# A change to a kernel

A Trainium2 kernel in raw Bass. Each change is traced through the code before it is run; then its result is given, and at the end why.

## The inputs

From the reference program:

~~~python
kernel_name = 'mk_adj_preln_d1_adj_r2_c5be2c'
_drawn_inputs = setup_inputs
def setup_inputs(seed: int=0):
    np.random.seed(seed)
    _w = jnp.asarray
    def _rec_inputs():
        import jax
        import jax.numpy as jnp
        _gk = jax.random.key(seed)
        x = -0.0005146 + 1 * jax.random.normal(jax.random.fold_in(_gk, 1), (8, 1024, 128), jnp.float32)
        _w = (1.0 + jnp.arange(1024, dtype=jnp.float32)) ** (-0.5)
        _w = _w / _w.mean()
        _pij = jnp.clip(0.015625 * _w[:, None] * _w[None, :], 0.0, 1.0)
        _a = jax.random.uniform(jax.random.fold_in(_gk, 2), (8, 1024, 1024)) < _pij
        adj = _a.astype(jnp.int32)
        return (x, adj)
    x, adj = _rec_inputs()
    def _L0_gnn_setup():
        import jax, jax.numpy as jnp
        import numpy as np
        B, N, C, OUT, S = (4, 1024, 128, 128, 25)
        DENSITY = 0.008
        key = jax.random.key(seed)
        kA, kX, kW = jax.random.split(key, 3)
        A = jax.random.bernoulli(kA, DENSITY, (B, N, N)).astype(jnp.int32)
        X = jax.random.normal(kX, (B, N, C), dtype=jnp.float32)
        W = jax.random.normal(kW, (2 * C, OUT), dtype=jnp.float32) * np.float32(1.0 / np.sqrt(2 * C))
        b = jnp.zeros((OUT,), dtype=jnp.float32)
        return {'A': A, 'X': X, 'W': W, 'b': b}
    _L0_gnn_all = _L0_gnn_setup()
    _L0_gnn_in = {k: v for k, v in _L0_gnn_all.items() if k in ('W', 'b')}
    del _L0_gnn_all
    return {'x': x, 'adj': adj, 'L0_gnn_W': _L0_gnn_in['W'], 'L0_gnn_b': _L0_gnn_in['b']}
def setup_inputs(seed=0):
    import zlib
    import numpy as np
    out = dict(_drawn_inputs(seed))
    spreads = {'L0_gnn_b': (0.0, 0.1)}
    factors = {}
    for name, (base, spread) in spreads.items():
        noise = np.random.default_rng([zlib.crc32(name.encode()), seed]).standard_normal(out[name].shape)
        drawn = base * np.exp(spread * noise) if base else spread * noise
        out[name] = jnp.asarray(drawn.astype(out[name].dtype))
    for name, factor in factors.items():
        out[name] = (out[name] * factor).astype(out[name].dtype)
    return out
~~~

## The kernel

This version passes the check below.

~~~python
from contextlib import ExitStack
import concourse.bass as bass
from concourse import mybir
F32 = mybir.dt.float32
F16 = mybir.dt.float16
BF16 = mybir.dt.bfloat16
I32 = mybir.dt.int32
ALU = mybir.AluOpType
ACT = mybir.ActivationFunctionType
AX = mybir.AxisListType
P = 128
NEIGHBOURS = 25
BASE = 4
EPS = 1e-5
SCALE = 4096.0
BIG = 128.0
def build(nc, x, adj, W, b, out):
    B, N, C = x.shape
    K = N // P
    ROWS = 512
    Q = ROWS // P
    GROUPS = B * N // ROWS
    PER_BATCH = N // ROWS
    UNROLL = 2 * PER_BATCH
    ITERS = GROUPS // UNROLL
    PAIRS = K // 2
    HALF = K // 2
    PART = P // 4
    USES = BASE * PAIRS
    READ = USES - 2
    def spread_over(first, last):
        return [[k for k in range(K) if use == first + k * (last - first + 1) // K] for use in range(USES)]
    LATE_WITH, RANK_WITH = spread_over(5, 8), spread_over(10, 13)
    LATE_HOT_USES, COUNT_USE = (10, 11), 9
    PAST_USES = (6, 7, 8, 9)
    MASK_USES = (4, 9)
    STATS_USES, MOMENTS_USE, SPREAD_USE, GAIN_USE = (4, 5), 6, 7, 8
    CHAINS, LINK = 4, 2
    SKEWS = 16 * (2 * CHAINS - 1)
    TURNS = K // 2
    FIRST_RING = 2 * TURNS + K
    RING = 2 * K + TURNS
    LATE_AT, RANK_AT, TURN_AT = 0, K, 2 * K
    assert C == P and K == 8 and PER_BATCH == 2 and BASE == 4
    assert RING % 2 == 0 and FIRST_RING % 2 == 0
    adj_v = adj.rearrange("b (h p q) j -> (b h) p (q j)", p=P, q=Q)
    xres_v = x.rearrange("b (h p q) c -> (b h) p (q c)", p=P, q=Q)
    out_v = out.rearrange("b (h p q) c -> (b h) p (q c)", p=P, q=Q)
    x_v = x.rearrange("b (p k) c -> b p (k c)", k=K)
    with ExitStack() as ctx:
        def sb(name, shape, dt):
            return ctx.enter_context(nc.sbuf_tensor(name, shape, dt))
        def psum(name, shape, dt):
            return ctx.enter_context(nc.psum_tensor(name, shape, dt))
        def sem(name):
            return ctx.enter_context(nc.semaphore(name))
        ones = sb("ones", [P, P], BF16)
        eye = sb("eye", [P, P], BF16)
        eye32 = sb("eye32", [P, P], F32)
        upto = sb("upto", [P, P], BF16)
        before = sb("before", [P, P], BF16)
        rank_w = sb("rank_w", [P, P], BF16)
        minus_w = sb("minus_w", [P, P], BF16)
        numbers = sb("numbers", [P, 32], F32)
        numbers_i = sb("numbers_i", [P, 32], I32)
        half_w = sb("half_w", [P, P], BF16)
        half_ones = sb("half_ones", [P, P], BF16)
        late_bias = sb("late_bias", [P, K], F32)
        late_bias_i = sb("late_bias_i", [P, K], I32)
        bias_late = sb("bias_late", [P, 1], F32)
        bias_cut = sb("bias_cut", [P, 1], F32)
        bias_big = sb("bias_big", [P, 1], F32)
        bias_eps = sb("bias_eps", [P, 1], F32)
        bias_in = sb("bias_in", [3, C], F32)
        bias_part = sb("bias_part", [3, 3, C], BF16)
        bias_rest = sb("bias_rest", [3, 2, C], F32)
        bias_sum = sb("bias_sum", [3, 3, C], BF16)
        bias_parts = sb("bias_parts", [3, Q * C], BF16)
        w_in = sb("w_in", [P, 2, C], F32)
        w_scaled = sb("w_scaled", [P, 2, C], F32)
        adj_in = sb("adj_in", [P, 2, Q * N], I32)
        mask = sb("mask", [P, Q, N], BF16)
        mask_t = sb("mask_t", [P, K, ROWS], BF16)
        lower = sb("lower", [P, ROWS], F16)
        prefix = sb("prefix", [P, K, ROWS], F16)
        past = sb("past", [P, K, ROWS], BF16)
        rank = sb("rank", [P, 2, K, ROWS], BF16)
        late = sb("late", [P, K, ROWS], BF16)
        late_skew = sb("late_skew", [P, K, ROWS], BF16)
        late_rank = sb("late_rank", [P, K, ROWS], BF16)
        late_most = sb("late_most", [P, 1], F32)
        late_other = sb("late_other", [1, CHAINS], F32)
        late_rounds = sb("late_rounds", [P, 2], I32)
        hot = sb("hot", [P, 3, K, ROWS], F16)
        late_hot = sb("late_hot", [P, K, ROWS], F16)
        x_in = sb("x_in", [P, K, C], F32)
        stats = sb("stats", [P, K, 6], F32)
        moments = sb("moments", [P, K, 2], F32)
        held = sb("held", [P, 4], F32)
        spread = sb("spread", [P, K], F32)
        gain = sb("gain", [P, K], F32)
        h32 = sb("h32", [P, K, C], F32)
        h_hi = sb("h_hi", [P, 2, K, C], F16)
        h_lo = sb("h_lo", [P, 2, K, C], F16)
        hi_skew = sb("hi_skew", [P, 2, K, C], F16)
        lo_skew = sb("lo_skew", [P, 2, K, C], F16)
        h_t = sb("h_t", [P, 2, PER_BATCH, Q, P], F32)
        best = sb("best", [P, 2, 2, 2, ROWS], F32)
        agg_t = sb("agg_t", [P, ROWS], F32)
        xres = sb("xres", [P, 2, Q * C], F32)
        picked = [psum(f"picked{s}", [P, 2, ROWS], F32) for s in range(2)]
        ring = [psum(f"ring{s}", [P, ROWS], F32) for s in range(2)]
        ring16 = [r[:, :].bitcast(BF16).rearrange("p (k r) -> p k r", k=2) for r in ring]
        side = psum("side", [P, ROWS], F32)
        final = psum("final", [P, ROWS], F32)
        adj_loaded = [sem(f"adj_loaded{s}") for s in range(2)]
        xres_loaded = [sem(f"xres_loaded{s}") for s in range(2)]
        stored = [sem(f"stored{s}") for s in range(2)]
        x_loaded = sem("x_loaded")
        weights_loaded = sem("weights_loaded")
        bias_step = sem("bias_step")
        basics_made = sem("basics_made")
        consts_made = sem("consts_made")
        mask_made = sem("mask_made")
        ring_written = sem("ring_written")
        lower_written = sem("lower_written")
        lowered = sem("lowered")
        past_made = sem("past_made")
        ring_read = sem("ring_read")
        prefix_step = sem("prefix_step")
        late_made = sem("late_made")
        late_skewed = sem("late_skewed")
        h_skewed = sem("h_skewed")
        count_written = sem("count_written")
        late_reduced = sem("late_reduced")
        rounds_known = sem("rounds_known")
        hot_made = sem("hot_made")
        picked_written = sem("picked_written")
        picked_copied = sem("picked_copied")
        picked_read = sem("picked_read")
        late_hot_made = [sem(f"late_hot_made{s}") for s in range(2)]
        late_written = [sem(f"late_written{s}") for s in range(2)]
        late_read = [sem(f"late_read{s}") for s in range(2)]
        fold_step = sem("fold_step")
        agg_made = sem("agg_made")
        final_written = sem("final_written")
        result_made = sem("result_made")
        stats_made = sem("stats_made")
        moments_made = sem("moments_made")
        spread_made = sem("spread_made")
        gain_made = sem("gain_made")
        centred = sem("centred")
        normed_made = sem("normed_made")
        h_made = sem("h_made")
        lo_made = sem("lo_made")
        h_written = sem("h_written")
        h_turned = sem("h_turned")
        block = ctx.enter_context(nc.Block())
        def over_groups(eng, step):
            with eng.Fori(0, ITERS - 1) as it:
                for u in range(UNROLL):
                    step(it, u)
            for u in range(UNROLL):
                step(ITERS - 1, u)
        def g_of(it, u):
            return it * UNROLL + u
        def batch_of(it, u):
            return it * (UNROLL // PER_BATCH) + u // PER_BATCH
        def at_end(it, u, ahead):
            return isinstance(it, int) and it * UNROLL + u + ahead >= GROUPS
        def ring_of(it, u):
            skipped = TURNS if at_end(it, u, 1) else 0
            return (it * UNROLL + u) * RING + FIRST_RING - skipped
        def class_sums(eng, engine, g):
            eng.wait_ge(lowered, g + 1)
            for k in range(K):
                if k:
                    eng.wait_ge(prefix_step, g * K + k)
                first = lower[:, :] if k == 0 else prefix[:, k - 1, :]
                engine.tensor_tensor(prefix[:, k, :], first, mask_t[:, k, :], ALU.add).then_inc(prefix_step, 1)
        @block.sync
        def _(sp):
            def load_adj(g, slot):
                sp.dma_start(adj_in[:, slot, :], adj_v[g]).then_inc(adj_loaded[slot], 16)
            def load_xres(g, slot):
                sp.dma_start(xres[:, slot, :], xres_v[g]).then_inc(xres_loaded[slot], 16)
            def load_x(batch):
                sp.dma_start(x_in[:, :, :].rearrange("p k c -> p (k c)"), x_v[batch]).then_inc(x_loaded, 16)
            def skew(dst, src, signal):
                for r in range(CHAINS):
                    turn = LINK * r
                    sp.dma_start(dst[r::CHAINS, turn:K, :], src[r::CHAINS, 0:K - turn, :]).then_inc(signal, 16)
                    if r:
                        sp.dma_start(dst[r::CHAINS, 0:turn, :], src[r::CHAINS, K - turn:K, :]).then_inc(signal, 16)
            def skew_late(g):
                sp.wait_ge(late_made, PAIRS * (g + 1))
                skew(late_skew, late, late_skewed)
            def skew_h(batch, slot):
                sp.wait_ge(h_made, 2 * batch + 2)
                skew(hi_skew[:, slot], h_hi[:, slot], h_skewed)
                sp.wait_ge(lo_made, batch + 1)
                skew(lo_skew[:, slot], h_lo[:, slot], h_skewed)
            load_adj(0, 0)
            load_x(0)
            load_adj(1, 1)
            sp.dma_start(w_in[:, :, :], W.rearrange("(s p) n -> p s n", p=P)).then_inc(weights_loaded, 16)
            for i in range(3):
                sp.dma_start(bias_in[i:i + 1, :], b.rearrange("(a n) -> a n", a=1)).then_inc(weights_loaded, 16)
            load_xres(0, 0)
            for g in (0, 1):
                sp.wait_ge(mask_made, Q * (g + 1))
                load_adj(g + 2, g)
            skew_h(0, 0)
            skew_late(0)
            def step(it, u):
                g = g_of(it, u)
                if not at_end(it, u, 1):
                    sp.wait_ge(result_made, g + 1)
                    load_xres(g + 1, (u + 1) % 2)
                if u % PER_BATCH == 0 and not at_end(it, u, PER_BATCH):
                    sp.wait_ge(normed_made, batch_of(it, u) + 1)
                    load_x(batch_of(it, u) + 1)
                if not at_end(it, u, 1):
                    skew_late(g + 1)
                    if u % PER_BATCH == PER_BATCH - 1:
                        skew_h(batch_of(it, u + 1), ((u + 1) // PER_BATCH) % 2)
                sp.wait_ge(result_made, g + 2)
                sp.dma_start(out_v[g], xres[:, u % 2, :]).then_inc(stored[u % 2], 16)
                sp.wait_ge(stored[u % 2], 16 * (it * (UNROLL // 2) + u // 2 + 1))
                if not at_end(it, u, 4):
                    load_adj(g + 4, u % 2)
            over_groups(sp, step)
        @block.gpsimd
        def _(pool):
            nc.gpsimd.memset(ones[:, :], 1.0).then_inc(basics_made, 1)
            nc.gpsimd.memset(eye32[:, :], 1.0).then_inc(basics_made, 1)
            nc.gpsimd.iota(numbers_i[:, :], pattern=[[1, 32]], base=0, channel_multiplier=0).then_inc(basics_made, 1)
            nc.gpsimd.iota(late_bias_i[:, :], pattern=[[0, CHAINS], [P, LINK]], base=1, channel_multiplier=1).then_inc(basics_made, 1)
            nc.gpsimd.memset(half_ones[:, :], 0.5).then_inc(basics_made, 1)
            nc.gpsimd.memset(bias_cut[:, :], -float(NEIGHBOURS)).then_inc(basics_made, 1)
            nc.gpsimd.memset(bias_big[:, :], -BIG).then_inc(basics_made, 1)
            nc.gpsimd.memset(bias_eps[:, :], EPS).then_inc(basics_made, 1)
            nc.gpsimd.memset(bias_late[:, :], -(BASE + 0.5)).then_inc(basics_made, 1)
            pool.wait_ge(basics_made, 9)
            line = dict(pattern=[[1, P]], channel_multiplier=-1, fill=0.0)
            nc.gpsimd.affine_select(out=eye[:, :], in_=ones[:, :], compare_op=ALU.is_equal, base=0, **line).then_inc(basics_made, 1)
            nc.gpsimd.affine_select(out=upto[:, :], in_=ones[:, :], compare_op=ALU.is_ge, base=0, **line).then_inc(basics_made, 1)
            nc.gpsimd.affine_select(out=before[:, :], in_=ones[:, :], compare_op=ALU.is_gt, base=0, **line).then_inc(basics_made, 1)
            nc.gpsimd.affine_select(out=eye32[:, :], in_=eye32[:, :], compare_op=ALU.is_equal, base=0, **line).then_inc(basics_made, 1)
            def low_part(batch, slot):
                pool.wait_ge(h_made, 2 * batch + 2)
                nc.gpsimd.tensor_tensor(h_lo[:, slot, :, :], h32[:, :, :], h_hi[:, slot, :, :], ALU.subtract).then_inc(lo_made, 1)
            def normalize(batch):
                pool.wait_ge(gain_made, 2 * batch + 2)
                mean = moments[:, :, 0:1].to_broadcast([P, K, C])
                nc.gpsimd.tensor_tensor(h32[:, :, :], x_in[:, :, :], mean, ALU.subtract).then_inc(centred, 1)
                pool.wait_ge(centred, batch + 1)
                scale = gain[:, :].unsqueeze(2).to_broadcast([P, K, C])
                nc.gpsimd.tensor_tensor(h32[:, :, :], h32[:, :, :], scale, ALU.mult).then_inc(normed_made, 1)
            normalize(0)
            low_part(0, 0)
            def step(it, u):
                g = g_of(it, u)
                if not at_end(it, u, 1):
                    class_sums(pool, nc.gpsimd, g + 1)
                if not at_end(it, u, 1):
                    if u % PER_BATCH == PER_BATCH - 1:
                        normalize(batch_of(it, u + 1))
                        low_part(batch_of(it, u + 1), ((u + 1) // PER_BATCH) % 2)
            over_groups(pool, step)
        @block.scalar
        def _(act):
            act.wait_ge(basics_made, 10)
            def turned_mask(at, n):
                act.wait_ge(ring_written, at + n + 1)
                nc.scalar.activation(mask_t[:, 2 * n:2 * n + 2, :], ring16[n % 2], ACT.Abs).then_inc(ring_read, 1)
            def make_mask(q, slot, loaded, turned):
                act.wait_ge(adj_loaded[slot], loaded)
                act.wait_ge(ring_written, turned)
                nc.scalar.activation(mask[:, q, :], adj_in[:, slot, q * N:(q + 1) * N], ACT.Sign).then_inc(mask_made, 1)
            def stage(at, k, dst, bias):
                act.wait_ge(ring_written, at + k + 1)
                nc.scalar.activation(dst[:, k, :], ring[k % 2][:, :], ACT.Relu, bias=bias).then_inc(ring_read, 1)
            def copy_lower(g):
                act.wait_ge(lower_written, g + 1)
                nc.scalar.copy(lower[:, :], side[:, :]).then_inc(lowered, 1)
            def find_past(g, p):
                act.wait_ge(prefix_step, g * K + 2 * p + 2)
                nc.scalar.activation(past[:, 2 * p:2 * p + 2, :], prefix[:, 2 * p:2 * p + 2, :], ACT.Relu,
                                     bias=bias_cut[:, 0:1]).then_inc(past_made, 1)
            def find_late(p, s, ranked):
                act.wait_ge(ring_read, ranked)
                nc.scalar.activation(late[:, 2 * p:2 * p + 2, :], rank[:, s, 2 * p:2 * p + 2, :], ACT.Sign,
                                     bias=bias_late[:, 0:1]).then_inc(late_made, 1)
            def spreads(batch):
                act.wait_ge(moments_made, K * batch + K)
                nc.scalar.activation(spread[:, :], moments[:, :, 1], ACT.Sqrt, bias=bias_eps[:, 0:1]).then_inc(spread_made, 1)
            def relu_parts(batch, slot):
                act.wait_ge(normed_made, batch + 1)
                nc.scalar.activation(h_hi[:, slot, :, :], h32[:, :, :], ACT.Relu).then_inc(h_made, 1)
                act.wait_ge(h_made, 2 * batch + 1)
                nc.scalar.activation(h32[:, :, :], h32[:, :, :], ACT.Relu).then_inc(h_made, 1)
            def turned_h(batch, slot):
                dst = h_t[:, slot, :, :, :].rearrange("c h q (a n) -> c n q h a", n=2)
                for n, bank in enumerate((side, final)):
                    act.wait_ge(h_written, 2 * batch + n + 1)
                    nc.scalar.copy(dst[:, n, :, :, :],
                                   bank[:, :].rearrange("c (q h a) -> c q h a", q=Q, h=PER_BATCH)).then_inc(h_turned, 1)
            def first_maxima(g, s, half):
                act.wait_ge(picked_written, g * USES + s + 1)
                nc.scalar.copy(best[:, half, s, :, :], picked[s][:, :, :]).then_inc(picked_copied, 1)
            for n in range(TURNS):
                turned_mask(0, n)
            copy_lower(0)
            for p in range(PAIRS):
                find_past(0, p)
            spreads(0)
            relu_parts(0, 0)
            for k in range(K):
                stage(TURNS, k, rank[:, 0], bias_big[:, 0:1])
            turned_h(0, 0)
            find_late(0, 0, FIRST_RING - TURNS)
            act.wait_ge(consts_made, 5)
            for s in range(2):
                first_maxima(0, s, 0)
            for p in range(1, PAIRS):
                find_late(p, 0, FIRST_RING - TURNS)
            for n in range(TURNS):
                turned_mask(FIRST_RING - TURNS, n)
            def step(it, u):
                g = g_of(it, u)
                at = ring_of(it, u)
                more = not at_end(it, u, 1)
                new_batch = more and u % PER_BATCH == PER_BATCH - 1
                batch, slot = batch_of(it, u + 1), ((u + 1) // PER_BATCH) % 2
                for use in range(PAIRS, USES):
                    if use in MASK_USES and not at_end(it, u, 2):
                        make_mask(MASK_USES.index(use), u % 2, 16 * (it * (UNROLL // 2) + u // 2 + 2), at)
                    if use == PAIRS and more:
                        copy_lower(g + 1)
                    for k in LATE_WITH[use]:
                        stage(at + LATE_AT, k, late_rank, late_bias[:, k:k + 1])
                    if use in PAST_USES and more:
                        find_past(g + 1, PAST_USES.index(use))
                    for k in RANK_WITH[use] if more else []:
                        stage(at + RANK_AT, k, rank[:, (u + 1) % 2], bias_big[:, 0:1])
                    if use == SPREAD_USE and new_batch:
                        spreads(batch)
                if new_batch:
                    relu_parts(batch, slot)
                if more:
                    for p in range(PAIRS):
                        find_late(p, (u + 1) % 2, at + RANK_AT + 2 * p + 2)
                if new_batch:
                    turned_h(batch, slot)
                if not at_end(it, u, 2):
                    for q in range(len(MASK_USES), Q):
                        make_mask(q, u % 2, 16 * (it * (UNROLL // 2) + u // 2 + 2), at)
                if more:
                    for s in range(2):
                        first_maxima(g + 1, s, (u + 1) % 2)
                if not at_end(it, u, 2):
                    for n in range(TURNS):
                        turned_mask(at + TURN_AT, n)
            over_groups(act, step)
        @block.tensor
        def _(pe):
            def take(at):
                if not isinstance(at, int) or at >= 2:
                    pe.wait_ge(ring_read, at - 1)
            def turn_mask(g, at, n):
                if n == 0:
                    pe.wait_ge(mask_made, Q * (g + 1))
                take(at + n)
                for j in range(2):
                    for q in range(Q):
                        last = nc.tensor.transpose(ring16[n % 2][:, j, q * P:(q + 1) * P], mask[:, q, 2 * n + j::K], eye[:, :])
                last.then_inc(ring_written, 1)
            def accumulate(at, k, terms):
                take(at + k)
                for i, (w, m) in enumerate(terms):
                    last = nc.tensor.matmul(ring[k % 2][:, :], w[:, :], m, start=(i == 0), stop=(i == len(terms) - 1))
                last.then_inc(ring_written, 1)
            def lower_sums(turned):
                for k in range(K):
                    if k % 2 == 0:
                        pe.wait_ge(ring_read, turned + k // 2 + 1)
                    last = nc.tensor.matmul(side[:, :], before[:, :], mask_t[:, k, :], start=(k == 0), stop=(k == K - 1))
                last.then_inc(lower_written, 1)
            def ranks(g, at, k):
                pe.wait_ge(past_made, g * PAIRS + k // 2 + 1)
                accumulate(at, k, [(rank_w, mask_t[:, k, :]), (minus_w, past[:, k, :])])
            def late_ranks(g, at, k):
                if k == 0:
                    pe.wait_ge(late_skewed, SKEWS * (g + 1))
                terms = [(half_w, late_skew[:, k, :])]
                if k % LINK:
                    terms.append((half_ones, late_skew[:, k - 1, :]))
                accumulate(at, k, terms)
            def count(g, more):
                if more:
                    pe.wait_ge(lowered, g + 2)
                else:
                    pe.wait_ge(rounds_known, g)
                for i in range(LINK):
                    for c in range(CHAINS):
                        last = nc.tensor.matmul(side[c * PART:(c + 1) * PART, :], half_ones[:, 0:PART], late_skew[:, LINK * c + i, :],
                                                start=(i == 0), stop=(i == LINK - 1))
                last.then_inc(count_written, 1)
            def turn_h(batch, first):
                pe.wait_ge(h_made, 2 * batch + 2)
                for n, bank in enumerate((side, final)):
                    if not first:
                        pe.wait_ge((rounds_known, result_made)[n], 2 * batch)
                    for j in range(4):
                        last = nc.tensor.transpose(bank[:, j * P:(j + 1) * P], h32[:, 4 * n + j, :], eye32[:, :])
                    last.then_inc(h_written, 1)
            def pick(dst, hi, lo, k, onehot, slot, start, stop):
                nc.tensor.matmul(dst, hi[:, slot, k, :], onehot, start=start, stop=False)
                return nc.tensor.matmul(dst, lo[:, slot, k, :], onehot, start=False, stop=stop)
            def pick_pair(g, use, slot):
                t, p = use // PAIRS, use % PAIRS
                if p == 0:
                    pe.wait_ge(hot_made, g * BASE + t + 1)
                if use in (2, 3):
                    pe.wait_ge(picked_copied, g * 2 + use - 1)
                if use > 3:
                    pe.wait_ge(picked_read, g * READ + use - 3)
                for j in range(2):
                    last = pick(picked[p % 2][:, j, :], h_hi, h_lo, 2 * p + j, hot[:, t % 3, 2 * p + j, :], slot, True, True)
                last.then_inc(picked_written, 1)
            def project(g, it, u, new_batch):
                slot = (u // PER_BATCH) % 2
                pe.wait_ge(result_made, g + 1)
                if u % PER_BATCH == 0:
                    pe.wait_ge(h_turned, 2 * batch_of(it, u) + 2)
                if new_batch:
                    pe.wait_ge(h_turned, 2 * batch_of(it, u + 1) + 2)
                part = u % PER_BATCH
                nc.tensor.matmul(final[:, :], ones[0:3, :], bias_parts[:, :], start=True, stop=False)
                for q in range(Q):
                    nc.tensor.matmul(final[:, q * C:(q + 1) * C], h_t[:, slot, part, q, :], w_scaled[:, 0, :],
                                     start=False, stop=False)
                pe.wait_ge(agg_made, g + 1)
                for q in range(Q):
                    last = nc.tensor.matmul(final[:, q * C:(q + 1) * C], agg_t[:, q * P:(q + 1) * P], w_scaled[:, 1, :],
                                            start=False, stop=(q == Q - 1))
                last.then_inc(final_written, 1)
            rounds_done = pe.alloc_register("pe_rounds_done")
            pe.reg_mov(rounds_done, 0)
            pe.wait_ge(basics_made, 10)
            for n in range(TURNS):
                turn_mask(0, 0, n)
            pe.wait_ge(basics_made, 13)
            lower_sums(0)
            pe.wait_ge(consts_made, 5)
            for k in range(K):
                ranks(0, TURNS, k)
            turn_h(0, True)
            pe.wait_ge(lo_made, 1)
            for use in range(PAIRS):
                pick_pair(0, use, 0)
            for n in range(TURNS):
                turn_mask(1, FIRST_RING - TURNS, n)
            pe.wait_ge(h_turned, 2)
            pe.wait_ge(consts_made, 10)
            def step(it, u):
                g = g_of(it, u)
                at = ring_of(it, u)
                more = not at_end(it, u, 1)
                slot = (u // PER_BATCH) % 2
                next_slot = ((u + 1) // PER_BATCH) % 2
                new_batch = more and u % PER_BATCH == PER_BATCH - 1
                done = pe.snap(rounds_done)
                for use in range(PAIRS, USES):
                    if use == USES - 1 and u % PER_BATCH == 0:
                        pe.wait_ge(h_skewed, 2 * SKEWS * (batch_of(it, u) + 1))
                    pick_pair(g, use, slot)
                    if use == PAIRS and more:
                        lower_sums(at - TURNS)
                    for k in LATE_WITH[use]:
                        late_ranks(g, at + LATE_AT, k)
                    if K - 1 in LATE_WITH[use]:
                        count(g, more)
                    for k in RANK_WITH[use] if more else []:
                        ranks(g + 1, at + RANK_AT, k)
                if new_batch:
                    turn_h(batch_of(it, u + 1), False)
                pe.wait_ge(rounds_known, 1)
                pe.wait_ge(rounds_known, g + 1)
                n = pe.value_load(late_rounds[0:1, u % 2:u % 2 + 1], min_val=1, max_val=NEIGHBOURS)
                with pe.Fori(0, n) as r:
                    for s in range(2):
                        pe.wait_ge(picked_read, (g + 1) * READ - 1 + s)
                        pe.wait_ge(late_hot_made[s], done + (r + (g + 1)))
                        pe.wait_ge(late_read[s], done + r + 1)
                        for j in range(2):
                            for i in range(LINK):
                                k = s * HALF + j * LINK + i
                                last = pick(picked[s][:, j, :], hi_skew, lo_skew, k, late_hot[:, k, :], slot, i == 0, i == LINK - 1)
                        last.then_inc(late_written[s], 1)
                pe.reg_add(rounds_done, rounds_done, n)
                if more:
                    done = pe.snap(rounds_done)
                    if new_batch:
                        pe.wait_ge(lo_made, batch_of(it, u + 1) + 1)
                    for use in (0, 1):
                        pe.wait_ge(late_read[use], done + 1)
                        pick_pair(g + 1, use, next_slot)
                if not at_end(it, u, 2):
                    turn_mask(g + 2, at + TURN_AT, 0)
                if more:
                    pick_pair(g + 1, 2, next_slot)
                if not at_end(it, u, 2):
                    turn_mask(g + 2, at + TURN_AT, 1)
                if more:
                    pick_pair(g + 1, 3, next_slot)
                if not at_end(it, u, 2):
                    turn_mask(g + 2, at + TURN_AT, 2)
                    turn_mask(g + 2, at + TURN_AT, 3)
                project(g, it, u, new_batch)
            over_groups(pe, step)
        @block.vector
        def _(dve):
            def make_mask(q, slot, loaded, turned):
                dve.wait_ge(adj_loaded[slot], loaded)
                if turned is not None:
                    dve.wait_ge(ring_written, turned)
                nc.vector.tensor_scalar(mask[:, q, :], adj_in[:, slot, q * N:(q + 1) * N], 0.0, None,
                                        ALU.not_equal).then_inc(mask_made, 1)
            def stats_of(batch, classes):
                dve.wait_ge(x_loaded, 16 * batch + 16)
                for k in classes:
                    nc.vector.bn_stats(stats[:, k, :], x_in[:, k, :]).then_inc(stats_made, 1)
            def moments_of(batch):
                dve.wait_ge(stats_made, K * (batch + 1))
                nc.vector.memset(held[:, 3:4], 0.0)
                for k in range(K):
                    nc.vector.bn_aggr(moments[:, k, :], stats[:, k, :]).then_inc(moments_made, 1)
            def make_gain(batch):
                dve.wait_ge(spread_made, batch + 1)
                nc.vector.reciprocal(gain[:, :], spread[:, :]).then_inc(gain_made, 1)
                dve.wait_ge(gain_made, 2 * batch + 1)
                nc.vector.tensor_scalar(gain[:, :], gain[:, :], SCALE, None, ALU.mult).then_inc(gain_made, 1)
            def make_hot(t, s):
                nc.vector.tensor_scalar(hot[:, (t - 1) % 3, :, :], rank[:, s, :, :], float(t), None,
                                        ALU.is_equal).then_inc(hot_made, 1)
            def count_rounds(g, s):
                dve.wait_ge(count_written, g + 1)
                nc.vector.tensor_reduce(late_most[:, :], side[:, :], AX.X, ALU.max).then_inc(late_reduced, 1)
                dve.wait_ge(late_reduced, (CHAINS + 1) * g + 1)
                for c in range(CHAINS):
                    nc.vector.tensor_scalar(late_other[:, c:c + 1], late_most[c * PART:c * PART + 1, :], LINK * P / 2, 1.0, ALU.add,
                                            ALU.max).then_inc(late_reduced, 1)
                dve.wait_ge(late_reduced, (CHAINS + 1) * (g + 1))
                nc.vector.tensor_reduce(late_rounds[0:1, s:s + 1], late_other[:, :], AX.X, ALU.max).then_inc(rounds_known, 1)
            def take_pair(g, use, half):
                s = use % 2
                if use < PAIRS:
                    dve.wait_ge(picked_copied, 2 * g + s + 1)
                dve.wait_ge(picked_written, g * USES + use + 1)
                nc.vector.tensor_tensor(best[:, half, s, :, :], picked[s][:, :, :], best[:, half, s, :, :],
                                        ALU.max).then_inc(picked_read, 1)
            def make_late_hot(i, which):
                part = slice(i * HALF, (i + 1) * HALF)
                nc.vector.tensor_scalar(late_hot[:, part, :], late_rank[:, part, :], which, None,
                                        ALU.is_equal).then_inc(late_hot_made[i], 1)
            def finish_group(g, s, loaded):
                dve.wait_ge(final_written, g + 1)
                dve.wait_ge(xres_loaded[s], loaded)
                nc.vector.scalar_tensor_tensor(out=xres[:, s, :], in0=final[:, :], scalar=0.0, in1=xres[:, s, :],
                                               op0=ALU.max, op1=ALU.add).then_inc(result_made, 1)
            rounds_done = dve.alloc_register("dve_rounds_done")
            dve.reg_mov(rounds_done, 0)
            for i, opened in enumerate((result_made, late_read[0], late_read[1])):
                nc.vector.memset(held[:, i:i + 1], 0.0).then_inc(opened, 1)
            for q in range(Q):
                make_mask(q, 0, 16, None)
            stats_of(0, range(K))
            moments_of(0)
            dve.wait_ge(basics_made, 13)
            nc.vector.tensor_copy(numbers[:, :], numbers_i[:, :]).then_inc(consts_made, 1)
            nc.vector.scalar_tensor_tensor(out=rank_w[:, :], in0=eye[:, :], scalar=BIG, in1=upto[:, :], op0=ALU.mult,
                                           op1=ALU.add).then_inc(consts_made, 1)
            nc.vector.tensor_scalar(late_bias[:, :], late_bias_i[:, :], 0.5, -BIG / 2, ALU.mult, ALU.add).then_inc(consts_made, 1)
            dve.wait_ge(consts_made, 2)
            nc.vector.tensor_scalar(half_w[:, :], rank_w[:, :], 0.5, None, ALU.mult).then_inc(consts_made, 1)
            nc.vector.tensor_scalar(minus_w[:, :], eye[:, :], -BIG, None, ALU.mult).then_inc(consts_made, 1)
            class_sums(dve, nc.vector, 0)
            make_gain(0)
            for q in range(Q):
                make_mask(q, 1, 16, TURNS)
            dve.wait_ge(ring_read, FIRST_RING - TURNS)
            make_hot(1, 0)
            make_hot(2, 0)
            dve.wait_ge(weights_loaded, 64)
            nc.vector.tensor_scalar(w_scaled[:, :, :], w_in[:, :, :], 1.0 / SCALE, None, ALU.mult).then_inc(consts_made, 1)
            rest = bias_in
            for i in range(3):
                nc.vector.tensor_copy(bias_part[:, i, :], rest[:, :]).then_inc(bias_step, 1)
                dve.wait_ge(bias_step, 2 * i + 1)
                if i < 2:
                    nc.vector.tensor_tensor(bias_rest[:, i, :], rest[:, :], bias_part[:, i, :], ALU.subtract).then_inc(bias_step, 1)
                    rest = bias_rest[:, i, :]
                    dve.wait_ge(bias_step, 2 * i + 2)
            nc.vector.tensor_scalar(bias_sum[:, 0, :], bias_part[:, 0, :], eye32[0:3, 0:1], None, ALU.mult).then_inc(bias_step, 1)
            for i in (1, 2):
                dve.wait_ge(bias_step, 5 + i)
                nc.vector.scalar_tensor_tensor(out=bias_sum[:, i, :], in0=bias_part[:, i, :], scalar=eye32[0:3, i:i + 1],
                                               in1=bias_sum[:, i - 1, :], op0=ALU.mult, op1=ALU.add).then_inc(bias_step, 1)
            dve.wait_ge(bias_step, 8)
            for q in range(Q):
                nc.vector.tensor_copy(bias_parts[:, q * C:(q + 1) * C], bias_sum[:, 2, :]).then_inc(consts_made, 1)
            take_pair(0, 2, 0)
            make_hot(3, 0)
            take_pair(0, 3, 0)
            def step(it, u):
                g, s = g_of(it, u), u % 2
                at = ring_of(it, u)
                more = not at_end(it, u, 1)
                new_batch = more and u % PER_BATCH == PER_BATCH - 1
                batch = batch_of(it, u + 1)
                for use in range(PAIRS, USES):
                    t, p = use // PAIRS, use % PAIRS
                    take_pair(g, use, s)
                    if use == 5:
                        make_hot(BASE, s)
                    if use == COUNT_USE:
                        count_rounds(g, s)
                    if use in LATE_HOT_USES:
                        dve.wait_ge(ring_read, at + RANK_AT)
                        make_late_hot(LATE_HOT_USES.index(use), numbers[:, 1:2])
                    if use in STATS_USES and new_batch:
                        half = STATS_USES.index(use)
                        stats_of(batch, range(half * HALF, (half + 1) * HALF))
                    if use == MOMENTS_USE and new_batch:
                        moments_of(batch)
                    if use == GAIN_USE and new_batch:
                        make_gain(batch)
                if more:
                    dve.wait_ge(ring_read, at + TURN_AT)
                    make_hot(1, 1 - s)
                done = dve.snap(rounds_done)
                dve.wait_ge(rounds_known, 1)
                dve.wait_ge(rounds_known, g + 1)
                n = dve.value_load(late_rounds[0:1, s:s + 1], min_val=1, max_val=NEIGHBOURS)
                with dve.Fori(0, n) as r:
                    for i in range(2):
                        dve.wait_ge(late_written[i], done + r + 1)
                        nc.vector.tensor_tensor(best[:, s, i, :, :], picked[i][:, :, :], best[:, s, i, :, :],
                                                ALU.max).then_inc(late_read[i], 1)
                        make_late_hot(i, numbers[:, bass.ds(r + 2, 1)])
                dve.reg_add(rounds_done, rounds_done, n)
                done = dve.snap(rounds_done)
                for i in range(2):
                    dve.wait_ge(late_read[i], done + 1)
                nc.vector.tensor_tensor(best[:, s, 0, :, :], best[:, s, 0, :, :], best[:, s, 1, :, :], ALU.max).then_inc(fold_step, 1)
                dve.wait_ge(fold_step, g + 1)
                nc.vector.tensor_tensor(agg_t[:, :], best[:, s, 0, 0, :], best[:, s, 0, 1, :], ALU.max).then_inc(agg_made, 1)
                if more:
                    make_hot(2, 1 - s)
                    take_pair(g + 1, 2, 1 - s)
                    make_hot(3, 1 - s)
                if more:
                    take_pair(g + 1, 3, 1 - s)
                finish_group(g, s, 16 * (it * (UNROLL // 2) + u // 2 + 1))
            over_groups(dve, step)
_INS = ["x", "adj", "L0_gnn_W", "L0_gnn_b"]
def kernel(**inputs):
    import numpy as _np
    import concourse.bacc as _bacc
    from concourse import mybir as _mybir
    from concourse.bass_utils import run_bass_kernel_spmd as _run
    nc = _bacc.Bacc("TRN2", target_bir_lowering=False, num_devices=1)
    arrays, args = {}, []
    for name in _INS:
        a = _np.ascontiguousarray(inputs[name])
        arrays[f"in_{name}_dram"] = a
        args.append(nc.dram_tensor(f"in_{name}_dram", a.shape, _mybir.dt.from_np(a.dtype), kind="ExternalInput").ap())
    shape = inputs["x"].shape
    args.append(nc.dram_tensor("out_0_dram", shape, _mybir.dt.float32, kind="ExternalOutput").ap())
    build(nc, *args)
    r = _run(nc, [arrays], core_ids=[0])
    return r.results[0]["out_0_dram"]
~~~

## The check

Each version is built for the chip and then run in the instruction-level simulator with its race detector on. The run must end, and the outputs must be finite and agree with the reference within bounds. A version can fail by a data race, a semaphore race, a deadlock, NaN or inf, wrong values, a read of memory that it has not written, or a refusal by the build. The simulator fills memory that was never written with NaN and refuses most reads of bytes that still belong to an earlier tile.

## Change 1, to the kernel above

~~~diff
--- before.py
+++ after.py
@@ -30,10 +30,8 @@
     READ = USES - 2
     def spread_over(first, last):
         return [[k for k in range(K) if use == first + k * (last - first + 1) // K] for use in range(USES)]
-    LATE_WITH, RANK_WITH = spread_over(5, 8), spread_over(10, 13)
-    LATE_HOT_USES, COUNT_USE = (10, 11), 9
-    PAST_USES = (6, 7, 8, 9)
-    MASK_USES = (4, 9)
+    LATE_WITH, PREFIX_WITH, RANK_WITH = spread_over(5, 8), spread_over(5, 12), spread_over(9, 13)
+    LATE_HOT_USES, COUNT_USE, MASK_USES = (10, 11), 9, (4, 9)
     STATS_USES, MOMENTS_USE, SPREAD_USE, GAIN_USE = (4, 5), 6, 7, 8
     CHAINS, LINK = 4, 2
     SKEWS = 16 * (2 * CHAINS - 1)
@@ -81,8 +79,6 @@
         adj_in = sb("adj_in", [P, 2, Q * N], I32)
         mask = sb("mask", [P, Q, N], BF16)
         mask_t = sb("mask_t", [P, K, ROWS], BF16)
-        lower = sb("lower", [P, ROWS], F16)
-        prefix = sb("prefix", [P, K, ROWS], F16)
         past = sb("past", [P, K, ROWS], BF16)
         rank = sb("rank", [P, 2, K, ROWS], BF16)
         late = sb("late", [P, K, ROWS], BF16)
@@ -123,11 +119,9 @@
         consts_made = sem("consts_made")
         mask_made = sem("mask_made")
         ring_written = sem("ring_written")
-        lower_written = sem("lower_written")
-        lowered = sem("lowered")
+        prefix_written = sem("prefix_written")
         past_made = sem("past_made")
         ring_read = sem("ring_read")
-        prefix_step = sem("prefix_step")
         late_made = sem("late_made")
         late_skewed = sem("late_skewed")
         h_skewed = sem("h_skewed")
@@ -171,13 +165,6 @@
         def ring_of(it, u):
             skipped = TURNS if at_end(it, u, 1) else 0
             return (it * UNROLL + u) * RING + FIRST_RING - skipped
-        def class_sums(eng, engine, g):
-            eng.wait_ge(lowered, g + 1)
-            for k in range(K):
-                if k:
-                    eng.wait_ge(prefix_step, g * K + k)
-                first = lower[:, :] if k == 0 else prefix[:, k - 1, :]
-                engine.tensor_tensor(prefix[:, k, :], first, mask_t[:, k, :], ALU.add).then_inc(prefix_step, 1)
         @block.sync
         def _(sp):
             def load_adj(g, slot):
@@ -262,8 +249,6 @@
             def step(it, u):
                 g = g_of(it, u)
                 if not at_end(it, u, 1):
-                    class_sums(pool, nc.gpsimd, g + 1)
-                if not at_end(it, u, 1):
                     if u % PER_BATCH == PER_BATCH - 1:
                         normalize(batch_of(it, u + 1))
                         low_part(batch_of(it, u + 1), ((u + 1) // PER_BATCH) % 2)
@@ -281,13 +266,9 @@
             def stage(at, k, dst, bias):
                 act.wait_ge(ring_written, at + k + 1)
                 nc.scalar.activation(dst[:, k, :], ring[k % 2][:, :], ACT.Relu, bias=bias).then_inc(ring_read, 1)
-            def copy_lower(g):
-                act.wait_ge(lower_written, g + 1)
-                nc.scalar.copy(lower[:, :], side[:, :]).then_inc(lowered, 1)
-            def find_past(g, p):
-                act.wait_ge(prefix_step, g * K + 2 * p + 2)
-                nc.scalar.activation(past[:, 2 * p:2 * p + 2, :], prefix[:, 2 * p:2 * p + 2, :], ACT.Relu,
-                                     bias=bias_cut[:, 0:1]).then_inc(past_made, 1)
+            def find_past(g, k):
+                act.wait_ge(prefix_written, g * K + k + 1)
+                nc.scalar.activation(past[:, k, :], side[:, :], ACT.Relu, bias=bias_cut[:, 0:1]).then_inc(past_made, 1)
             def find_late(p, s, ranked):
                 act.wait_ge(ring_read, ranked)
                 nc.scalar.activation(late[:, 2 * p:2 * p + 2, :], rank[:, s, 2 * p:2 * p + 2, :], ACT.Sign,
@@ -311,13 +292,13 @@
                 nc.scalar.copy(best[:, half, s, :, :], picked[s][:, :, :]).then_inc(picked_copied, 1)
             for n in range(TURNS):
                 turned_mask(0, n)
-            copy_lower(0)
-            for p in range(PAIRS):
-                find_past(0, p)
             spreads(0)
             relu_parts(0, 0)
             for k in range(K):
-                stage(TURNS, k, rank[:, 0], bias_big[:, 0:1])
+                find_past(0, k)
+                if k:
+                    stage(TURNS, k - 1, rank[:, 0], bias_big[:, 0:1])
+            stage(TURNS, K - 1, rank[:, 0], bias_big[:, 0:1])
             turned_h(0, 0)
             find_late(0, 0, FIRST_RING - TURNS)
             act.wait_ge(consts_made, 5)
@@ -336,12 +317,10 @@
                 for use in range(PAIRS, USES):
                     if use in MASK_USES and not at_end(it, u, 2):
                         make_mask(MASK_USES.index(use), u % 2, 16 * (it * (UNROLL // 2) + u // 2 + 2), at)
-                    if use == PAIRS and more:
-                        copy_lower(g + 1)
                     for k in LATE_WITH[use]:
                         stage(at + LATE_AT, k, late_rank, late_bias[:, k:k + 1])
-                    if use in PAST_USES and more:
-                        find_past(g + 1, PAST_USES.index(use))
+                    for k in PREFIX_WITH[use] if more else []:
+                        find_past(g + 1, k)
                     for k in RANK_WITH[use] if more else []:
                         stage(at + RANK_AT, k, rank[:, (u + 1) % 2], bias_big[:, 0:1])
                     if use == SPREAD_USE and new_batch:
@@ -385,10 +364,14 @@
                 for k in range(K):
                     if k % 2 == 0:
                         pe.wait_ge(ring_read, turned + k // 2 + 1)
-                    last = nc.tensor.matmul(side[:, :], before[:, :], mask_t[:, k, :], start=(k == 0), stop=(k == K - 1))
-                last.then_inc(lower_written, 1)
+                    nc.tensor.matmul(side[:, :], before[:, :], mask_t[:, k, :], start=(k == 0), stop=(k == K - 1))
+            def prefix_sums(g, k):
+                if k:
+                    pe.wait_ge(past_made, g * K + k)
+                nc.tensor.matmul(side[:, :], eye[:, :], mask_t[:, k, :], start=False, stop=True,
+                                 skip_group_check=True).then_inc(prefix_written, 1)
             def ranks(g, at, k):
-                pe.wait_ge(past_made, g * PAIRS + k // 2 + 1)
+                pe.wait_ge(past_made, g * K + k + 1)
                 accumulate(at, k, [(rank_w, mask_t[:, k, :]), (minus_w, past[:, k, :])])
             def late_ranks(g, at, k):
                 if k == 0:
@@ -397,21 +380,18 @@
                 if k % LINK:
                     terms.append((half_ones, late_skew[:, k - 1, :]))
                 accumulate(at, k, terms)
-            def count(g, more):
-                if more:
-                    pe.wait_ge(lowered, g + 2)
-                else:
-                    pe.wait_ge(rounds_known, g)
+            def count(g):
+                pe.wait_ge(result_made, g + 1)
                 for i in range(LINK):
                     for c in range(CHAINS):
-                        last = nc.tensor.matmul(side[c * PART:(c + 1) * PART, :], half_ones[:, 0:PART], late_skew[:, LINK * c + i, :],
+                        last = nc.tensor.matmul(final[c * PART:(c + 1) * PART, :], half_ones[:, 0:PART], late_skew[:, LINK * c + i, :],
                                                 start=(i == 0), stop=(i == LINK - 1))
                 last.then_inc(count_written, 1)
             def turn_h(batch, first):
                 pe.wait_ge(h_made, 2 * batch + 2)
                 for n, bank in enumerate((side, final)):
-                    if not first:
-                        pe.wait_ge((rounds_known, result_made)[n], 2 * batch)
+                    if n == 1 and not first:
+                        pe.wait_ge(rounds_known, 2 * batch)
                     for j in range(4):
                         last = nc.tensor.transpose(bank[:, j * P:(j + 1) * P], h32[:, 4 * n + j, :], eye32[:, :])
                     last.then_inc(h_written, 1)
@@ -455,7 +435,10 @@
             lower_sums(0)
             pe.wait_ge(consts_made, 5)
             for k in range(K):
-                ranks(0, TURNS, k)
+                prefix_sums(0, k)
+                if k:
+                    ranks(0, TURNS, k - 1)
+            ranks(0, TURNS, K - 1)
             turn_h(0, True)
             pe.wait_ge(lo_made, 1)
             for use in range(PAIRS):
@@ -481,7 +464,9 @@
                     for k in LATE_WITH[use]:
                         late_ranks(g, at + LATE_AT, k)
                     if K - 1 in LATE_WITH[use]:
-                        count(g, more)
+                        count(g)
+                    for k in PREFIX_WITH[use] if more else []:
+                        prefix_sums(g + 1, k)
                     for k in RANK_WITH[use] if more else []:
                         ranks(g + 1, at + RANK_AT, k)
                 if new_batch:
@@ -547,7 +532,7 @@
                                         ALU.is_equal).then_inc(hot_made, 1)
             def count_rounds(g, s):
                 dve.wait_ge(count_written, g + 1)
-                nc.vector.tensor_reduce(late_most[:, :], side[:, :], AX.X, ALU.max).then_inc(late_reduced, 1)
+                nc.vector.tensor_reduce(late_most[:, :], final[:, :], AX.X, ALU.max).then_inc(late_reduced, 1)
                 dve.wait_ge(late_reduced, (CHAINS + 1) * g + 1)
                 for c in range(CHAINS):
                     nc.vector.tensor_scalar(late_other[:, c:c + 1], late_most[c * PART:c * PART + 1, :], LINK * P / 2, 1.0, ALU.add,
@@ -586,7 +571,6 @@
             dve.wait_ge(consts_made, 2)
             nc.vector.tensor_scalar(half_w[:, :], rank_w[:, :], 0.5, None, ALU.mult).then_inc(consts_made, 1)
             nc.vector.tensor_scalar(minus_w[:, :], eye[:, :], -BIG, None, ALU.mult).then_inc(consts_made, 1)
-            class_sums(dve, nc.vector, 0)
             make_gain(0)
             for q in range(Q):
                 make_mask(q, 1, 16, TURNS)
~~~

### Trace

1. Hunks in order.
- Schedule: PREFIX_WITH spread(5,12); RANK_WITH moves to spread(9,13); PAST_USES goes.
- SBUF `lower`, `prefix` go; semaphores `lower_written`, `lowered`, `prefix_step` go; `prefix_written` comes.
- `class_sums` goes from the helpers, Pool and DVE.
- ACT: `copy_lower` goes; `find_past(g, k)` reads `side`, one `past` class each. The prologue is interleaved, after `relu_parts`.
- PE: `lower_sums` loses its signal; `prefix_sums` adds `eye` times mask class k into `side`; `ranks` waits per class.
- `count` moves from `side` to `final`, waiting on `result_made`; `turn_h` keeps one wait, for `final`; `count_rounds` reads `final`.

2. Schedule values. PREFIX_WITH puts k at use 5+k, so 5..12. RANK_WITH is 9+5k//8: classes 0,1 at 9; 2,3 at 10; 4 at 11; 5,6 at 12; 7 at 13. LATE_WITH is 5,5,6,6,7,7,8,8. Ring order (late 0..7, rank 8..15) is kept, since late ends at use 8 and rank starts at use 9.

3. Arithmetic of `side`. Formerly `prefix[k]` was `before` sums over all classes plus masks of classes 0..k. Now `lower_sums` starts with start=True at k=0, and each `prefix_sums` adds mask k with start=False. On the bits: the start matmul clears the bank and all 128 partitions × 512 columns are written, so the bits are set and later matmuls add. An ACT read leaves bits alone, and the Trainium skill's PSUM page allows a synchronised read of a partial sum mid-group. Counts up to 1024 are exact in fp32. `past` = Relu(sum − 25) in bf16 is as before. The values match.

4. Legality. `eye` and `mask_t` are both bf16 [128,128] and [128,512]; output is one fp32 bank. ACT may read PSUM and writes SBUF bf16. `skip_group_check=True` is a builder argument whose definition is not printed; the verdict cannot rest on it. PSUM stays 4+2+1+1 = 8 banks. `eye` is the tenth `basics_made` increment, and PE waits for 10, then 13.

5. Does `prefix_sums(k)` write `side` while ACT reads class k−1? `pe.wait_ge(past_made, g * K + k)`: for g=1, k=1 this is 9, reached by `find_past(1,0)` after 8 from group 0. For k=0 there is no wait. What precedes it on `side` is `lower_sums(g+1)` at use 4, on the same engine. The h transposes apart, that one overwrites data last read by `find_past(g,7)`; PE already passed `ranks(g,7)` with `past_made >= g*8+8`. Ordered.

6. `side` against the h transposes. `turn_h` n=0 no longer waits. It comes after use 13, where `ranks(g+1, 7)` waited for `past_made >= (g+1)*8+8`, hence every ACT read is over. The next writer, `lower_sums` of the following step, follows `project` with `h_turned >= 2*batch+2`. In the prologue, `pe.wait_ge(h_turned, 2)` stands before the steps. Closed on both sides.

7. `final` now has three users. Count(g) at use 8: earlier reader is `finish_group(g-1)`. `result_made` begins at 1 by memset, so finish(g−1) gives g+1, precisely the wait. For g=0 the wait of 1 is the memset, and the earlier reader `turned_h(0,0)` is covered by `h_turned` 2. For an even g after a new batch, `project(g-1)` waited for `h_turned`.

8. Does `turn_h` overwrite `final` before DVE reduces it? New batch b comes in step g=2b−1; `wait_ge(rounds_known, 2 * batch)` is g+1, raised only after `late_reduced` shows the reduce is complete. For the steps without a new batch, `project` follows PE's `rounds_known >= g+1`. The count matmuls write four 32-partition quadrants, each starting at i=0 with its own cleared bits, so the reduce reads a fully written bank. Last step, g=15: result_made 16 from finish(14), reachable. No conflict.

9. Prologue progress. ACT does turned masks, spreads(0), relu_parts(0,0), then past 0. Spreads needs DVE moments, which precede its waits on constants; DVE `make_gain` needs `spread_made`, then Pool normalizes, then ACT Relu. None of these needs a prefix. PE: prefix 0; prefix 1 (past 1), ranks 0; prefix 2 (past 2), ranks 1. ACT: past 0; past 1, stage 0; past 2, stage 1. At k=7: prefix 7, ranks 6, ranks 7 after past 8; ACT past 7, stage 6, stage 7. The sequences mesh.

10. Steady-state progress. At use 5, PE issues late 0,1 then prefix 0; ACT stages late 0,1 then past 0. At use 8: late 6,7, count, prefix 3, where ACT runs late 6,7 then past 3. Count's wait on finish(g−1) needs only project(g−1) and xres, both earlier. At use 9: prefix 4 then ranks 0,1, against past 4, then stages. At use 12: prefix 7, ranks 5,6; past 7, stages 5,6. At use 13: ranks 7 needs past 7, already due at 12. No cycle.

11. Does `past` get overwritten early? `find_past(g+1,k)` waits for `prefix_written`, whose matmul follows `ranks(g)` on PE, and matmuls complete in program order. `mask_t` is rewritten by `turned_mask` after `ring_written` of transposes that follow all prefix matmuls. Both hold.

12. Earlier ranks and `late_skew`: `find_late` for g+1 may start when ranks 0,1 are staged (use 9), letting SP rewrite `late_skew`. Count(g) is at use 8, ahead in PE order, so its reads are complete. `rank[(u+1)%2]` at use 9 overwrites group g−1's half, last read by DVE `make_hot(BASE)` and ACT find_late long before. Safe.

13. Removed Pool waits on `lowered`: does `normalize` now overrun `h32`? It waits `gain_made >= 2*batch+2`, coming from DVE after ACT's `spreads` at use 7, which follows ACT's previous `turned_h`, itself after `h_written`. PE's reads of old `h32` are done. `h_lo[slot]` is written after `h_made`; its skew from two batches back was awaited through `h_skewed` by PE, which reaches ACT through ring and prefix signals. `moments` and `gain` rewrites follow `normed_made` via ACT, PE and `picked_written`. Removed names have no remaining use.

14. Weighing: no fault was met. The riskiest new access is PE's reuse of `side` under ACT's reads, closed by `pe.wait_ge(past_made, g * K + k)`; next is count in `final`, closed by `pe.wait_ge(result_made, g + 1)`. The residual doubt is the builder's treatment of the reopened accumulation. The forecast is a pass.

Verdict before the run: it passes the check (chance of passing: 88 in 100).

### Result

The version passed the check. It also gave the right result on a Trainium2 chip.

## Why change 1 passed

A near version deadlocked:

~~~text
DeadlockException: Deadlock detected!
simulate(): machine quiescent with 12 timeline(s) still parked — deadlock:
  Core 0: ACT waits for PE, PE waits for ACT.
  The program has branches, so an instruction said to be still to come may never run.
  Core 0: ACT is stuck at I-519 (Activation, kernel.py:268): ring_written (Sem112) is 19 and must be >= 25. PE I-1605 (Matmult, kernel.py:361) adds 1 on each pass of its loop, and PE is stuck in that loop at I-1631; 143 more instructions would add to it.
[cut]
~~~

From that version to this one:

~~~diff
--- before.py
+++ after.py
@@ -31,6 +31,6 @@
     def spread_over(first, last):
         return [[k for k in range(K) if use == first + k * (last - first + 1) // K] for use in range(USES)]
-    LATE_WITH, PREFIX_WITH, RANK_WITH = spread_over(5, 10), spread_over(5, 12), spread_over(6, 13)
-    LATE_HOT_USES, COUNT_USE, MASK_USES = (12, 13), 11, (4, 9)
+    LATE_WITH, PREFIX_WITH, RANK_WITH = spread_over(5, 8), spread_over(5, 12), spread_over(9, 13)
+    LATE_HOT_USES, COUNT_USE, MASK_USES = (10, 11), 9, (4, 9)
     STATS_USES, MOMENTS_USE, SPREAD_USE, GAIN_USE = (4, 5), 6, 7, 8
     CHAINS, LINK = 4, 2
~~~

The riskiest point is the order of ring slots, fixed by `LATE_AT, RANK_AT, TURN_AT = 0, K, 2 * K`: all eight late slots come before the first rank slot. PE waits in `take` with `pe.wait_ge(ring_read, at - 1)`, and ACT adds 1 to `ring_read` per stage. This rule comes from the code. Here `spread_over(5, 8)` ends the late classes at use 8 and `spread_over(9, 13)` begins the ranks at use 9, so PE issues slots in counting order.

The near version had `spread_over(5, 10)` with `spread_over(6, 13)`. For g=0, `at` is 16. Uses 5 and 6 issue late classes 0, 1, 2, so `ring_written` reaches 19. Rank 0 is also due at use 6: PE needs `ring_read` 16+8−1 = 23, while at most 19 can come. ACT needs `ring_written` 16+8+0+1 = 25. The message shows exactly 19 against 25; PE's own wait is not printed and is likely that one.

The reused banks are closed as well. `pe.wait_ge(past_made, g * K + k)` keeps each addition into `side` behind ACT's read of the previous class. `pe.wait_ge(result_made, g + 1)` keeps `count` in `final` behind `finish_group(g-1)`. The Trainium skill's PSUM page allows a synchronised read of a partial sum within a group.

The trace in hindsight. The forecast was right. Step 2 decided it with "late ends at use 8 and rank starts at use 9", and step 10 walked the uses; the near run failed on that very order. Steps 5 to 8 close the bank reuse with correct counts.

Step 12 is false in "may start when ranks 0,1 are staged (use 9)": in ACT's program `find_late` stands after the whole use loop, so it follows the stage of rank 7 at use 13. The conclusion that `count(g)` comes earlier still holds. The same step's claim about the `rank` half, "long before", names no wait.

The doubt of steps 4 and 14 about `skip_group_check=True` is settled: the build accepted it, and the chip result was right.

To carry over. When work that shares a counted ring is rescheduled, list the slot numbers in issue order on both engines. With the wait `at - 1` of this two-bank ring, a slot issued while two or more lower slots are still to be issued makes the count wait unreachable.
